# A change to a kernel

A Trainium2 kernel in Tile for eight cores. Each change is traced through the code before it is run; then its result is given, and at the end why.

## The inputs

From the reference program:

~~~python
kernel_name = 'mk_adaln_d1_jaxref_r4_ea2fef'
~~~

The reference program's inputs, by name, type and shape, before any split over the cores:

~~~text
L0_attn_x: bfloat16 [8, 512, 256]
L0_attn_ln_gamma: bfloat16 [256]
L0_attn_ln_beta: bfloat16 [256]
L0_attn_W_in: bfloat16 [1024, 256]
L0_attn_conv_w: bfloat16 [512, 1, 4]
L0_attn_conv_b: bfloat16 [512]
L0_attn_W_out: bfloat16 [256, 512]
L0_attn_A: bfloat16 [16, 16]
L0_attn_Bm: bfloat16 [16, 512]
L0_attn_Cm: bfloat16 [16, 512]
L0_ffn_w1: bfloat16 [8, 256, 1024]
L0_ffn_b1: bfloat16 [8, 1024]
L0_ffn_w2: bfloat16 [8, 1024, 256]
L0_ffn_b2: bfloat16 [8, 256]
L0_ffn_wr: bfloat16 [256, 8]
L0_ffn_br: bfloat16 [8]
L0_c: bfloat16 [8, 256]
L0_wmod: bfloat16 [256, 1536]
~~~

## The kernel

This version passes the check below. Parts that the changes do not touch are left out, as marked.

~~~python
import concourse.bass as bass
import concourse.tile as tile
from concourse import mybir
from concourse.libnrt import PhysicalAddress, get_dma_mask_from_physical, logical_to_physical_core_id
from concourse.kernels.custom_comms.operand import DstId, remote_transfer
BF = mybir.dt.bfloat16
FH = mybir.dt.float16
F32 = mybir.dt.float32
I32 = mybir.dt.int32
U32 = mybir.dt.uint32
ET = mybir.EngineType
OP = mybir.AluOpType
AF = mybir.ActivationFunctionType
AX = mybir.AxisListType
EPS = 1e-5
KEEP = set("""b1 erow slr x2 xh fin ident identh onesH iota_h pcol gsb mT c1T gT gb2 vals slot P gate ds4 b1T pcol_i vec ot_0 ot_1""".split()) | {
    f"w{m}_{e}" for m in (1, 2) for e in range(8)}
BLK = (0, 1, 4, 5)
CORES = ("core_a", "core_b", "hbm")
def input_shard_spec():
    return {
        "L0_attn_x": (CORES, None, None),
        "L0_c": (CORES, None),
    }
def kernel(tc, ins, outs):
# ... lines 26 to 30 left out
    with ExitStack() as ctx:
        cp = ctx.enter_context(tc.tile_pool(name="cp", bufs=1))
        every = cp.tile([128, 4, 8, 256], BF, name="every")
        actx = ExitStack()
        cur = {"p": cp}
        def T(name, shape, dt=F32):
            return (cp if name in KEEP else cur["p"]).tile(shape, dt, name=name)
        cur["p"] = actx.enter_context(tc.tile_pool(name="ap", bufs=1))
        wp = actx.enter_context(tc.tile_pool(name="wp", bufs=2))
# ... lines 40 to 45 left out
        wmod = T("wmod", [128, 2, 1536], BF)
        wmod_v = wmod_d[:, :].rearrange("(k p) n -> p k n", p=128)
        nc.sync.dma_start(out=wmod[:, :, 0:512], in_=wmod_v[:, :, 0:512])
        win = T("win", [128, 8, 256], BF)
        win_v = win_d[:, :].rearrange("(h p q) d -> p h q d", h=2, p=128)
# ... lines 51 to 53 left out
        nc.sync.dma_start(out=bm[:], in_=ins["L0_attn_Bm"][:, :])
        nc.sync.dma_start(out=wmod[:, :, 512:1536], in_=wmod_v[:, :, 512:1536])
        wout = T("wout", [128, 2, 512], BF)
        nc.sync.dma_start(out=wout[:], in_=wout_d[:, :].rearrange("(k p) i -> p k i", p=128))
        a_nat = T("a_nat", [16, 16], BF)
        convw = T("convw", [128, 4, 4], BF)
# ... lines 60 to 62 left out
        nc.sync.dma_start(out=vrow[0:16, :], in_=ins["L0_ffn_b2"][:, :].rearrange("e (k d) -> (e k) d", k=2))
        wr = T("wr", [128, 2, 8], BF)
        nc.sync.dma_start(out=wr[:], in_=ins["L0_ffn_wr"][:, :].rearrange("(k p) e -> p k e", p=128))
        cm = T("cm", [128, 512], BF)
        convb_h = T("convb_h", [128, 4], BF)
# ... lines 68 to 73 left out
        man = ctx.enter_context(tc.manual_schedule(engines={ET.PE, ET.DVE, ET.Activation, ET.Pool}))
        onesb = T("onesb", [128, 128], BF)
        nc.vector.memset(onesb[:], 1.0)
        onesf = T("onesf", [128, 128])
        nc.vector.memset(onesf[:], 1.0)
# ... lines 79 to 81 left out
        nc.scalar.activation(warm[:], onesf[0:1, 0:8], AF.Silu)
        ident = T("ident", [128, 128], BF)
        nc.gpsimd.affine_select(out=ident[:], in_=onesb[:], pattern=[[-1, 128]], compare_op=OP.is_equal,
                                fill=0.0, base=0, channel_multiplier=1)
        nc.gpsimd.dma_start(out=a_nat[:], in_=ins["L0_attn_A"][:, :])
        nc.gpsimd.dma_start(out=convw[:], in_=ins["L0_attn_conv_w"][:, :, :].rearrange("(p q) o k -> p q (o k)", p=128))
        sel = T("sel", [128, 128], BF)
        nc.gpsimd.affine_select(out=sel[:], in_=onesb[:], pattern=[[1, 128]], compare_op=OP.is_equal,
                                fill=0.0, base=-112, channel_multiplier=-1)
        pw_all = T("pw", [128, 9, 32])
# ... lines 92 to 101 left out
        mrow_b, m8row_b = T("mrow_b", [128, 144], BF), T("m8row_b", [128, 128], BF)
        br = T("br", [128, 8], BF)
        m64row_b = T("m64row_b", [128, 112], BF)
        for t_ in (pw_all[:], br[:], cm[:], mrow[:], m8row[:], m64row[:]):
            nc.vector.memset(t_, 0.0)
        for r_ in (mrow, m8row, m64row):
            nc.vector.tensor_copy(r_[0:16, 0:16], ident[0:16, 0:16])
        nc.gpsimd.dma_start(out=cm[0:16, :], in_=ins["L0_attn_Cm"][:, :])
        nc.gpsimd.dma_start(out=br[0:1, :], in_=ins["L0_ffn_br"][:].rearrange("(o e) -> o e", o=1))
        for t_ in (btl[:], state[:], hcar[:], mrow_b[:], m8row_b[:], m64row_b[:], xp[:, :, 0:3], c3[:], zbt[:, :, 0:112], z2[:, 0:112]):
            nc.vector.memset(t_, 0.0)
# ... lines 113 to 120 left out
        def rstd_of(var, name, between=()):
            between = list(between)
            def gap():
                if between:
                    between.pop(0)()
            n = var.shape[-1]
            ve, yi, t, r = T(name + "v", [128, n]), T(name + "i", [128, n], I32), T(name + "t", [128, n]), T(name, [128, n])
            nc.vector.tensor_scalar_add(ve[:], var, EPS)
# ... lines 129 to 134 left out
            nc.vector.scalar_tensor_tensor(out=t[:], in0=t[:], scalar=0.6122585141758884, in1=ve[:], op0=OP.mult, op1=OP.mult)
            gap()
            nc.vector.scalar_tensor_tensor(out=t[:], in0=t[:], scalar=-2.0429872213244833, in1=t[:], op0=OP.add, op1=OP.mult)
            gap()
            nc.vector.scalar_tensor_tensor(out=r[:], in0=t[:], scalar=1.8759771596373278, in1=y, op0=OP.add, op1=OP.mult)
            while between:
                gap()
            return r
        def stats(dst, src):
            st = wp.tile([128, 6], F32, name="bnst", bufs=4)
            nc.vector.bn_stats(out=st[:], in_=src)
            return lambda: nc.vector.bn_aggr(out=dst, in_=st[:])
        def gatefix(out, g, name):
            sg, ab = T(name + "s", list(g.shape)), T(name + "a", list(g.shape))
            nc.vector.tensor_scalar(out=sg[:], in0=g, scalar1=0.0, scalar2=2.0, op0=OP.is_ge, op1=OP.mult)
            nc.vector.scalar_tensor_tensor(out=ab[:], in0=g, scalar=-1.0, in1=g, op0=OP.mult, op1=OP.max)
            nc.vector.tensor_scalar_max(ab[:], ab[:], 0.25)
            nc.vector.scalar_tensor_tensor(out=out, in0=sg[:], scalar=-1.0, in1=ab[:], op0=OP.add, op1=OP.mult)
        with tc.tile_pool(name="pa", bufs=1, space=bass.MemoryType.PSUM) as pa:
            def MM():
                return pa.tile([128, 512], F32, name="mm", bufs=8)
            def TR():
                return MM()[:].bitcast(BF)[:, 0:512]
            def SM():
                return MM()[:, 0:128]
            wps = MM()
            def spin(n, after=None):
                if after is not None:
                    nc.tensor.matmul(wps[0:4, 0:4], after, after, start=True, stop=True)
                for _ in range(n):
                    nc.tensor.matmul(wps[:], ident[:], ident[:].unsqueeze(1).broadcast_to([128, 4, 128]), start=True, stop=True)
            S = T("S", [128, 2, 128], BF)
            Sf = T("Sf", [128, 2])
            Sc = T("Sc", [128, 2, 2], BF)
            def power(k):
                ps = SM()
                nc.tensor.matmul(ps[0:16, 0:16], pw[k - 1][:, 16:32], pw[k - 1][:, 0:16], start=True, stop=True)
                nc.tensor.matmul(ps[0:16, 16:32], pw[k - 1][:, 0:16], pw[k - 1][:, 16:32], start=True, stop=True)
                nc.scalar.copy(pw[k][0:16, :], ps[0:16, 0:32])
            def modmm(o, c0, w, start=True):
                for k in range(2):
                    nc.tensor.matmul(o, S[:, k, :], wmod[:, k, c0:c0 + w], start=(start and k == 0), stop=(k == 1))
            def row(r, k, have, take):
                ps = SM()
                nc.tensor.matmul(ps[0:16, 0:take * 16], pw[k][:, 0:16], r[:, 0:take * 16], start=True, stop=True)
                return lambda: nc.scalar.copy(r[0:16, have * 16:(have + take) * 16], ps[0:16, 0:take * 16])
            winT = T("winT", [128, 2, 8, 128], BF)
            def wint(hh, k):
                ps = TR()
                for q in range(4):
                    nc.tensor.transpose(ps[:, q * 128:(q + 1) * 128], win[:, hh * 4 + q, k * 128:(k + 1) * 128], ident[:])
                return lambda: nc.scalar.copy(winT[:, k, hh * 4:hh * 4 + 4, :].rearrange("p q n -> p (q n)"), ps[:])
            xT = T("xT", [128, 2, 512], BF)
            def xtr(k):
                ps = TR()
                for j in range(4):
                    nc.tensor.transpose(ps[:, j * 128:(j + 1) * 128], x[:, j, k * 128:(k + 1) * 128], ident[:])
                return lambda: nc.scalar.copy(xT[:, k, :], ps[:])
            mv1, mv2, mv3 = T("mv1", [128, 4, 2]), T("mv2", [128, 4, 2]), T("mv3", [128, 4, 2])
            sa, ca1, ga = modbc[:, 0, :], modbc[:, 1, :], modbc[:, 2, :]
            diag = T("diag", [128, 4, 128], BF)
            convwf = T("convwf", [128, 16])
            def mkdiag(lo, hi):
                for i in range(lo, hi):
                    nc.gpsimd.tensor_scalar(out=diag[:, i, :], in0=ident[:], scalar1=convwf[:, i:i + 1], scalar2=None, op0=OP.mult)
            spin(3)
            psca, pssa = MM(), MM()
            psc_ = MM()
            for k in range(2):
                nc.tensor.matmul(psc_[:, k * 128:(k + 1) * 128], c_row[0:1, k * 128:(k + 1) * 128], onesb[0:1, 0:128],
                                 start=True, stop=True)
            psA = TR()
            nc.tensor.transpose(psA[0:16, 0:16], a_nat[:], ident[0:16, 0:16])
            nc.tensor.matmul(psca[:, 0:256], o128[:], onesb[:].unsqueeze(1).broadcast_to([128, 2, 128]), start=True, stop=False)
            nc.scalar.activation(S[:], psc_[:, 0:256].rearrange("p (k n) -> p k n", k=2), AF.Silu)
            nc.scalar.copy(pw[0][0:16, 0:16], a_nat[:])
            nc.scalar.copy(pw[0][0:16, 16:32], psA[0:16, 0:16])
            nc.scalar.activation(Sf[:], psc_[:, 0:256:128], AF.Silu)
            nc.gpsimd.tensor_copy(Sc[:, :, 0], Sf[:])
            nc.gpsimd.tensor_sub(Sc[:, :, 1], Sf[:], Sc[:, :, 0])
            nc.gpsimd.tensor_copy(convwf[:], convw[:].rearrange("p q k -> p (q k)"))
            mkdiag(0, 4)
            spin(1)
            modmm(psca[:, 0:256], 256, 256, start=False)
            power(1)
            nc.scalar.copy(ca1, psca[:, 0:256])
# ... lines 221 to 231 left out
            def vmul(j):
                nc.vector.scalar_tensor_tensor(out=v[:, j, :], in0=x[:, j, :], scalar=mv1[:, j, 0:1], in1=ca1,
                                               op0=OP.subtract, op1=OP.mult)
            def hadd(j):
                nc.vector.scalar_tensor_tensor(out=h[:, j, :], in0=v[:, j, :], scalar=rs1[:, j:j + 1], in1=sa,
                                               op0=OP.mult, op1=OP.add)
            idle = lambda: None
            rs1 = rstd_of(mv1[:, :, 1], "rs1", [idle, idle, lambda: vmul(0), idle, lambda: vmul(1)])
            nc.vector.scalar_tensor_tensor(out=nb1[:], in0=mv1[:, :, 0], scalar=-1.0, in1=rs1[:], op0=OP.mult, op1=OP.mult)
# ... lines 241 to 253 left out
            w00 = wint(0, 0)
            spin(1)
            power(5)
            r3 = row(mrow, 3, 8, 1)
# ... lines 258 to 263 left out
            hadd(1)
            ag0 = stats(mv2[:, 0, :], h[:, 0, :])
            hadd(2)
            ag1 = stats(mv2[:, 1, :], h[:, 1, :])
            ag2 = stats(mv2[:, 2, :], h[:, 2, :])
            ag0()
            ag1()
            ag3 = stats(mv2[:, 3, :], h[:, 3, :])
            ag2()
            ag3()
            rs2 = rstd_of(mv2[:, :, 1], "rs2")
            nb2 = T("nb2", [128, 4])
            nc.vector.scalar_tensor_tensor(out=nb2[:, 3:4], in0=mv2[:, 3, 0:1], scalar=-1.0, in1=rs2[:, 3:4], op0=OP.mult, op1=OP.mult)
            hn = T("hn", [128, 4, 256], BF)
            for j in range(3):
                nc.vector.tensor_scalar(out=hn[:, j, :], in0=h[:, j, :], scalar1=mv2[:, j, 0:1], scalar2=rs2[:, j:j + 1],
                                        op0=OP.subtract, op1=OP.mult)
            w01 = wint(0, 1)
            spin(1)
            power(6)
            r8b = row(m8row, 5, 4, 4)
            nc.scalar.copy(m64row[0:16, 16:32], pw[6][0:16, 16:32])
            r8b()
            w01()
            w10 = wint(1, 0)
            spin(1)
            power(7)
            w10()
            w11 = wint(1, 1)
            psv = TR()
            nc.tensor.transpose(psv[:, 0:20], vrow[0:20, :], ident[0:20, 0:20])
            bmT = T("bmT", [128, 4, 16], BF)
            psb = TR()
            for q in range(4):
                nc.tensor.transpose(psb[:, q * 16:(q + 1) * 16], bm[:, q:512:4], ident[0:16, 0:16])
            power(8)
            nc.scalar.copy(vec[:], psv[:, 0:20])
            nc.scalar.copy(bmT[:].rearrange("p q s -> p (q s)"), psb[:, 0:64])
            psg = MM()
            modmm(psg[:, 0:256], 512, 256)
            nc.scalar.activation(hn[:, 3, :], h[:, 3, :], AF.Identity, bias=nb2[:, 3:4], scale=rs2[:, 3:4])
            psb2 = MM()
            for q in range(4):
                nc.tensor.matmul(psb2[0:16, 0:256], bmT[:, q, :], win[:, q, :], start=(q == 0), stop=(q == 3))
# ... lines 308 to 310 left out
            for k in (1, 0):
                for j in range(4):
                    nc.tensor.transpose(psx[k][:, j * 128:(j + 1) * 128], hn[:, j, k * 128:(k + 1) * 128], ident[:])
            gaf = T("gaf", [128, 256])
            nc.vector.tensor_scalar(out=xnT[:, 0, :], in0=psx[0][:], scalar1=gam[:, 0:1], scalar2=bet[:, 0:1], op0=OP.mult, op1=OP.add)
# ... lines 316 to 318 left out
            for k in range(2):
                ps = SM()
                nc.tensor.matmul(ps[:, 0:128], btl[:, k * 128:(k + 1) * 128], mrow[:, 0:128], start=True, stop=True)
                zc.append(ps)
            ra()
            for k in range(2):
                nc.scalar.copy(zbt[:, k, 112:240], zc[k][:, 0:128])
            gatefix(gaf[:], ga, "gfr")
            def xproj(q):
                ps = MM()
                for k in range(2):
                    nc.tensor.matmul(ps[:], winT[:, k, q, :], xnT[:, k, :], start=(k == 0), stop=(k == 1))
                nc.scalar.copy(xp[:, q, 3:515], ps[:])
# ... lines 332 to 334 left out
            def zproj(q):
                psz = MM()
                for k in range(2):
                    nc.tensor.matmul(psz[:], winT[:, k, 4 + q, :], xnT[:, k, :], start=(k == 0), stop=(k == 1))
                nc.scalar.activation(tz[:, q, :], psz[:], AF.Tanh, scale=0.5)
            def conv(q):
                psc = MM()
                for tap in range(4):
                    nc.tensor.matmul(psc[:], diag[:, q * 4 + tap, :], xp[:, q, tap:tap + 512], start=(tap == 0), stop=(tap == 3))
                nc.scalar.activation(xc[:, q, :], psc[:], AF.Silu, bias=convb[:, q:q + 1])
            def dconv(q):
                tp = [wp.tile([128, 512], BF, name=f"tp{i}", bufs=2) for i in range(4)]
                def taps():
                    for tap in range(4):
                        nc.vector.tensor_scalar(out=tp[tap][:], in0=xp[:, q, tap:tap + 512],
                                                scalar1=convwf[:, q * 4 + tap:q * 4 + tap + 1], scalar2=None, op0=OP.mult)
                def sums():
                    nc.vector.tensor_add(tp[0][:], tp[0][:], tp[1][:])
                    nc.vector.tensor_add(tp[2][:], tp[2][:], tp[3][:])
                    nc.vector.tensor_add(tp[0][:], tp[0][:], tp[2][:])
                return taps, sums, lambda: nc.scalar.activation(xc[:, q, :], tp[0][:], AF.Silu, bias=convb[:, q:q + 1])
            nc.gpsimd.tensor_copy(mrow_b[0:16, :], mrow[0:16, :])
            nc.gpsimd.tensor_copy(m8row_b[0:16, :], m8row[0:16, :])
# ... lines 358 to 373 left out
            s1 = T("s1", [128, 64], BF)
            ps = SM()
            n = 0
            for i in range(8):
# ... lines 378 to 380 left out
                    n += 1
            nc.scalar.copy(s1[:], ps[:, 0:64])
            ps2 = SM()
            nc.tensor.matmul(ps2[:, 0:128], sel[:], m8row_b[:], start=True, stop=True)
            nc.scalar.copy(z2[:, 112:240], ps2[:, 0:128])
            w11()
            xproj(2)
            z3 = T("z3", [128, 112], BF)
            ps3 = SM()
            nc.tensor.matmul(ps3[:, 0:112], sel[:], m64row_b[:], start=True, stop=True)
            nc.scalar.copy(z3[:], ps3[:, 0:112])
            s2 = T("s2", [128, 8], BF)
            ps = SM()
            for i in range(8):
                nc.tensor.matmul(ps[:, 0:8], z2[:, (7 - i) * 16:(7 - i) * 16 + 128], s1[:, i:64:8], start=(i == 0), stop=(i == 7))
            nc.scalar.copy(s2[:], ps[:, 0:8])
            a1()
            c1_()
            psT = SM()
            for c in range(12):
                for k in range(2):
                    nc.tensor.matmul(psT[:, c * 2:c * 2 + 2], wmod[:, k, c * 128:(c + 1) * 128], Sc[:, k, :], start=(k == 0), stop=(k == 1))
            ps = SM()
            for k in range(7):
                nc.tensor.matmul(ps[0:16, k + 1:8], z3[:, k * 16:(k + 1) * 16], s2[:, 0:7 - k], start=(k == 0), stop=(k == 6),
                                 skip_group_check=True)
            nc.scalar.copy(c3[0:16, 1:8], ps[0:16, 1:8])
            t3()
            mT = T("mT", [128, 12])
            nc.vector.reduce_sum(mT[:], psT[:, 0:24].rearrange("p (c v) -> p c v", v=2), axis=AX.X)
            saT, sbT = mT[:, 0:2], mT[:, 6:8]
            zproj(1)
            ps = SM()
            for jc in range(1, 8):
                nc.tensor.matmul(ps[0:16, jc * 8:(jc + 1) * 8], ident[:, (jc - 1) * 16:jc * 16], s2[:], start=(jc == 1), stop=False,
                                 skip_group_check=True)
            for jc in range(8):
                nc.tensor.matmul(ps[0:16, jc * 8:(jc + 1) * 8], m8row_b[:, jc * 16:(jc + 1) * 16], c3[:], start=False, stop=True,
                                 skip_group_check=True)
            nc.scalar.copy(hcar[0:16].rearrange("p c j -> p j c"), ps[0:16, 0:64].rearrange("p (j c) -> p j c", j=8))
            c1T = T("c1T", [128, 2, 2])
            nc.vector.tensor_scalar_add(c1T[:], mT[:].rearrange("p (a b k) -> p a b k", a=2, b=3)[:, :, 1, :], 1.0)
            ca1T, cb1T = c1T[:, 0, :], c1T[:, 1, :]
            gT = T("gT", [128, 2, 2])
            gatefix(gT[:], mT[:].rearrange("p (a b k) -> p a b k", a=2, b=3)[:, :, 2, :], "gfc")
            gaT, gbT = gT[:, 0, :], gT[:, 1, :]
            a3()
            zproj(3)
            c3_()
            dg = T("dg", [128, 2, 128], BF)
            for k in range(2):
                nc.gpsimd.tensor_scalar(out=dg[:, k, :], in0=ident[:], scalar1=gaT[:, k:k + 1], scalar2=0.5, op0=OP.mult, op1=OP.mult)
            def bc8(v):
                return v.unsqueeze(2).broadcast_to([128, 2, 8])
            C = T("C", [128, 2, 32])
            wg, wg2 = T("wg", [128, 2, 8]), T("wg2", [128, 2, 8])
            rA, rG = T("rA", [128, 2, 2, 32], BF), T("rG", [128, 2, 2, 8], BF)
            kc = T("kc", [128, 4, 8])
            nc.gpsimd.tensor_tensor(out=C[:, :, 0:8], in0=wr[:], in1=bc8(cb1T), op=OP.mult)
            nc.gpsimd.tensor_tensor(out=C[:, :, 24:32], in0=wr[:], in1=bc8(sbT), op=OP.mult)
            nc.gpsimd.tensor_tensor(out=wg[:], in0=C[:, :, 0:8], in1=bc8(gaT), op=OP.mult)
            nc.gpsimd.tensor_tensor(out=C[:, :, 8:16], in0=wg[:], in1=bc8(ca1T), op=OP.mult)
            nc.gpsimd.tensor_tensor(out=C[:, :, 16:24], in0=wg[:], in1=bc8(saT), op=OP.mult)
            nc.gpsimd.tensor_scalar(out=wg2[:], in0=wg[:], scalar1=0.5, scalar2=None, op0=OP.mult)
            nc.gpsimd.tensor_copy(rA[:, :, 0, :], C[:])
            nc.gpsimd.tensor_copy(rG[:, :, 0, :], wg2[:])
            nc.gpsimd.tensor_sub(rA[:, :, 1, :], C[:], rA[:, :, 0, :])
            nc.gpsimd.tensor_sub(rG[:, :, 1, :], wg2[:], rG[:, :, 0, :])
            t2()
            ps = MM()
            for j in range(8):
                nc.tensor.matmul(ps[0:16, j * 64:(j + 1) * 64], ident[:, j * 16:(j + 1) * 16], s1[:], start=(j == 0), stop=False,
                                 skip_group_check=True)
            for j in range(8):
                nc.tensor.matmul(ps[0:16, j * 64:(j + 1) * 64], mrow_b[:, (j + 1) * 16:(j + 2) * 16],
                                 hcar[:].rearrange("p c j -> p (c j)"), start=False, stop=True, skip_group_check=True)
            nc.scalar.copy(state[0:16].rearrange("p n j -> p j n"), ps[0:16, :].rearrange("p (j n) -> p j n", j=8))
            state_f = state[:].rearrange("p n j -> p (n j)")
            a2()
            conv(0)
            zproj(0)
            c2_()
            def gate(q):
                psy = MM()
                nc.tensor.matmul(psy[:], ident[:], xc[:, q, :], start=True, stop=False)
                nc.tensor.matmul(psy[:], cm[:, q:512:4], state_f, start=False, stop=True)
                nc.vector.scalar_tensor_tensor(out=yT[:, q, :], in0=tz[:, q, :], scalar=1.0, in1=psy[:], op0=OP.add, op1=OP.mult)
            woutT = T("woutT", [128, 4, 256], BF)
            def woutt(k):
                ps = MM()
                for q in range(4):
                    nc.tensor.matmul(ps[:, q * 128:(q + 1) * 128], wout[:, k, q:512:4], dg[:, k, :], start=True, stop=True)
                return lambda: nc.scalar.copy(woutT[:, :, k * 128:(k + 1) * 128], ps[:].rearrange("p (q n) -> p q n", q=4))
            gate(1)
            gate(3)
            zproj(2)
            wt0 = woutt(0)
            wt0()
            wt1 = woutt(1)
            wt1()
            nc.scalar.activation(warm[:], onesf[0:1, 0:8], AF.Gelu)
            gate(0)
            psk = SM()
            for v_ in range(2):
                for k in range(2):
                    nc.tensor.matmul(psk[:, 0:32], onesb[:], rA[:, k, v_, :], start=(k == 0 and v_ == 0), stop=False, skip_group_check=True)
            nc.tensor.matmul(psk[:, 24:32], onesb[:], br[:], start=False, stop=True, skip_group_check=True)
            psw = SM()
            for q in range(4):
                for k in range(2):
                    nc.tensor.matmul(psw[:, q * 16:(q + 1) * 16], wout[:, k, q:512:4], rG[:, k].rearrange("p v e -> p (v e)"),
                                     start=(k == 0), stop=(k == 1))
            gate(2)
            ww, wwb = T("ww", [128, 4, 8]), T("wwb", [128, 4, 2, 8], BF)
            XW = T("XW", [128, 4, 16])
            nc.vector.reduce_sum(ww[:], psw[:, 0:64].rearrange("p (q v e) -> p q e v", q=4, v=2), axis=AX.X)
            nc.scalar.copy(kc[:].rearrange("p a e -> p (a e)"), psk[:, 0:32])
            csum, csp, cst, lb = [kc[:, i, :].unsqueeze(1).broadcast_to([128, 4, 8]) for i in range(4)]
            iota_h = T("iota_h", [128, 512], FH)
            iota_i = T("iota_i", [128, 512], I32)
            pcol_i = T("pcol_i", [128, 4], I32)
            nc.gpsimd.iota(iota_i[:], pattern=[[1, 512]], base=0, channel_multiplier=0)
            nc.gpsimd.iota(pcol_i[:], pattern=[[128, 4]], base=0, channel_multiplier=1)
            before = T("before", [128, 128], BF)
            nc.gpsimd.affine_select(out=before[:], in_=onesb[:], pattern=[[1, 128]], compare_op=OP.is_gt,
                                    fill=0.0, base=0, channel_multiplier=-1)
            iota8 = T("iota8", [128, 8])
            pcol = T("pcol", [128, 4])
            identh = T("identh", [128, 128], FH)
            onesH = T("onesH", [128, 128], FH)
            nc.gpsimd.tensor_copy(iota8[:], iota_i[:, 0:8])
            nc.gpsimd.tensor_copy(iota_h[:], iota_i[:])
            nc.gpsimd.tensor_copy(pcol[:], pcol_i[:])
            nc.gpsimd.tensor_copy(onesH[:], onesb[:])
            nc.gpsimd.tensor_copy(identh[:], ident[:])
            gb2 = T("gb2", [128, 8, 2])
            for dt_ in range(2):
                nc.gpsimd.tensor_scalar(out=gb2[:, :, dt_], in0=vec[:, dt_:16:2], scalar1=gbT[:, dt_:dt_ + 1], scalar2=None, op0=OP.mult)
            nc.gpsimd.memset(b1[:], 0.0)
            nc.gpsimd.dma_start(out=b1[0:8, :], in_=ins["L0_ffn_b1"][:, :])
            gsb = T("gsb", [128, 2, 1024], BF)
            nc.gpsimd.memset(gsb[:, :, 512:1024], 0.0)
            ots = [T(f"ot_{i}", [128, 2, 512], BF) for i in range(2)]
            for o in ots:
                nc.gpsimd.memset(o[:], 0.0)
            erow = T("erow", [128, 8, 512], BF)
            nc.gpsimd.tensor_copy(erow[:], ident[:, 0:8].unsqueeze(2).broadcast_to([128, 8, 512]))
            def tok(v):
                return v.unsqueeze(2).broadcast_to([128, 4, 8])
            px = [MM(), MM()]
            psl = SM()
            pxj = [px[j // 2][:, (j % 2) * 256:(j % 2) * 256 + 256] for j in range(4)]
            def outp(j, q):
                nc.tensor.matmul(pxj[j], yT[:, q, j * 128:(j + 1) * 128], woutT[:, q, :], start=(q == 1 and j % 2 == 0), stop=False,
                                 skip_group_check=True)
            psX = SM()
            for j in range(4):
                for k in range(2):
                    nc.tensor.matmul(psX[:, j * 32:(j + 1) * 32].rearrange("p (v e) -> p v e", v=2), xT[:, k, j * 128:(j + 1) * 128], rA[:, k, :, 0:16],
                                     start=(k == 0), stop=(k == 1))
            nc.vector.reduce_sum(XW[:], psX[:].rearrange("p (j v e) -> p j e v", j=4, v=2), axis=AX.X)
            nc.vector.tensor_copy(wwb[:, :, 0, :], ww[:])
            nc.vector.tensor_sub(wwb[:, :, 1, :], ww[:], wwb[:, :, 0, :])
            LA, Lt = T("LA", [128, 4, 8]), T("Lt", [128, 4, 8])
            nc.vector.tensor_tensor(out=LA[:], in0=csp, in1=tok(mv1[:, :, 0]), op=OP.mult)
            nc.vector.tensor_tensor(out=Lt[:], in0=XW[:, :, 0:8], in1=cst, op=OP.add)
            nc.vector.tensor_sub(LA[:], XW[:, :, 8:16], LA[:])
            nc.vector.tensor_tensor(out=LA[:], in0=LA[:], in1=tok(rs1[:]), op=OP.mult)
            nc.vector.tensor_add(LA[:], LA[:], Lt[:])
            for q in (1, 3, 0):
                for j in range(4):
                    outp(j, q)
            for j in range(4):
                nc.tensor.matmul(pxj[j], ident[:], xga[:, j, :], start=False, stop=False, skip_group_check=True)
            for j2 in (0, 2):
                for j in (j2, j2 + 1):
                    outp(j, 2)
            for j in range(4):
                for q in range(4):
                    nc.tensor.matmul(psl[:, j * 16:(j + 1) * 16], yT[:, q, j * 128:(j + 1) * 128],
                                     wwb[:, q].rearrange("p v e -> p (v e)"), start=(q == 0), stop=(q == 3))
            ag = [stats(mv3[:, j, :], pxj[j]) for j in range(2)]
            spin(2)
            ag += [stats(mv3[:, j, :], pxj[j]) for j in range(2, 4)]
            for f in ag:
# ... lines 566 to 569 left out
            Lm = T("Lm", [128, 4, 8])
            spin(3, mv3[:].rearrange("p j v -> p (j v)")[:, 0:4])
            rs3 = rstd_of(mv3[:, :, 1], "rs3", [
                lambda: nc.vector.reduce_sum(Lt[:], psl[:, 0:64].rearrange("p (j v e) -> p j e v", j=4, v=2), axis=AX.X),
                lambda: nc.vector.tensor_tensor(out=Lm[:], in0=csum, in1=tok(mv3[:, :, 0]), op=OP.mult),
                lambda: nc.vector.tensor_add(LA[:], LA[:], Lt[:]),
                lambda: None,
                lambda: nc.vector.tensor_sub(LA[:], LA[:], Lm[:]),
            ])
            spin(1, rs3[:])
            nb3 = T("nb3", [128, 4])
            nc.vector.tensor_tensor(out=LA[:], in0=LA[:], in1=tok(rs3[:]), op=OP.mult)
            nc.vector.scalar_tensor_tensor(out=nb3[:], in0=mv3[:, :, 0], scalar=-1.0, in1=rs3[:], op0=OP.mult, op1=OP.mult)
            nc.vector.tensor_tensor(out=lg[:], in0=LA[:], in1=lb, op=OP.add)
            spin(2, lg[:, 0, 0:4])
            for j in range(4):
                nc.scalar.activation(xh[:, j, :], pxj[j], AF.Identity, bias=nb3[:, j:j + 1], scale=rs3[:, j:j + 1])
            mx, ix = T("mx", [128, 4, 8]), T("ix", [128, 4, 8], U32)
            for j in range(4):
                nc.vector.max(mx[:, j, :], lg[:, j, :])
            for j in range(4):
                nc.vector.max_index(ix[:, j, :], mx[:, j, :], lg[:, j, :])
            oc = T("oc", [128, 4, 16], BF)
            i8b = iota8[:].unsqueeze(1).broadcast_to([128, 4, 8])
            ixb = ix[:, :, 0].unsqueeze(2).broadcast_to([128, 4, 8])
            nc.vector.tensor_tensor(out=oc[:, :, 0:8], in0=i8b, in1=ixb, op=OP.is_equal)
            nc.vector.tensor_tensor(out=oc[:, :, 8:16], in0=i8b, in1=ixb, op=OP.is_gt)
            psr, pst = SM(), SM()
            for i in range(4):
                nc.tensor.matmul(psr[:, 0:32], onesb[:], oc[:, i, 8:16].unsqueeze(1).broadcast_to([128, 4, 8]), start=(i == 0), stop=False,
                                 skip_group_check=True)
            for i in range(3):
                nc.tensor.matmul(psr[:, (i + 1) * 8:32], onesb[:], oc[:, i, 0:8].unsqueeze(1).broadcast_to([128, 3 - i, 8]),
                                 start=False, stop=False, skip_group_check=True)
            nc.tensor.matmul(psr[:, 0:32].rearrange("p (j e) -> p j e", j=4), before[:], oc[:, :, 0:8], start=False, stop=True,
                             skip_group_check=True)
            for j in range(4):
                nc.tensor.matmul(pst[:, 0:16], onesb[:], oc[:, j, :], start=(j == 0), stop=(j == 3))
            b1T = T("b1T", [128, 4, 8])
            psB = TR()
            for n, i in enumerate(BLK):
                nc.tensor.transpose(psB[:, n * 128:(n + 1) * 128], b1[:, i * 128:(i + 1) * 128], ident[:])
            nc.scalar.copy(b1T[:], psB[:].rearrange("p (n e) -> p n e", n=4)[:, :, 0:8])
            sl3 = T("sl3", [128, 4, 8])
# ... lines 614 to 616 left out
            slr = T("slr", [128, 512], FH)
            nc.vector.reduce_sum(slot[:], sl3[:], axis=AX.X)
            nc.vector.tensor_scalar_max(vals[:, 0:8], pst[0:1, 0:8], 48.0)
            nc.vector.tensor_copy(vals[:, 8:16], pst[0:1, 8:16])
            P = T("P", [128, 4, 512], BF)
            for j in range(4):
                nc.vector.tensor_scalar(out=P[:, j, :], in0=iota_h[:], scalar1=slot[:, j:j + 1], scalar2=None, op0=OP.is_equal)
            why = "counts of 512 tokens computed on this core"
            def counts(eng, *shape):
                _, v = nc.values_load_multi_w_load_instructions(vals[0:1, 0:8], engines=[eng.engine], min_val=48, max_val=512,
                                                                skip_runtime_bounds_check_because=why)
                def setup(e):
                    eng.move_shape([eng.shape_register(e)], [[(1, v[e]), *shape]])
                    if eng is nc.scalar and e >= 2:
                        eng.move_shape([eng.shape_register(8 + e)], [[(1, v[e]), (1, 1), (1, 1), (1, 1)]])
                for e in range(2 if eng is nc.scalar else 8):
                    setup(e)
                return setup
            _, vb = nc.values_load_multi_w_load_instructions(vals[0:1, 8:16], engines=[ET.DVE], min_val=0, max_val=512,
                                                             skip_runtime_bounds_check_because=why)
# ... lines 637 to 639 left out
            for j in range(4):
                nc.vector.tensor_scalar(out=ds4[:, j, :], in0=identh[:], scalar1=slot[:, j:j + 1], scalar2=None, op0=OP.mult)
            pg = [MM(), MM(), MM(), MM()]
            pieces = [(0, 0, 512), (1, 0, 256), (1, 256, 128), (1, 384, 128)]
            for i, (k, c, w) in enumerate(pieces):
# ... lines 645 to 657 left out
        cur["p"] = ctx.enter_context(tc.tile_pool(name="mp", bufs=1, reuse_waits="tile"))
        wp = ctx.enter_context(tc.tile_pool(name="wm", bufs=2, reuse_waits="tile"))
        OT = [T(f"OT{i}", [128, 1024], BF) for i in range(2)]
        PT = T("PT", [128, 4, 512], BF)
        with tc.tile_pool(name="pm", bufs=1, space=bass.MemoryType.PSUM) as pm:
            def W(dt=F32):
                return pm.tile([128, 2, 512], F32, name="w", bufs=3)
            def Q():
                return pm.tile([128, 512], F32, name="q", bufs=2)
            hms, ges = {}, {}
            def window(e):
                ges[e] = wp.tile([128, 2, 512], BF, name="ge", bufs=3)
                nc.vector.tensor_copy(ges[e][:], gsb[:, :, bass.ds(vb[e], 512)])
            def up(e, lo, hi):
# ... lines 672 to 675 left out
                if lo == 0:
                    hms[e] = wp.tile([128, 8, 512], BF, name="hm", bufs=2)
# ... lines 678 to 740 left out
            O = T("O", [128, 4, 256], BF)
# ... lines 742 to 766 left out
                def route(src_logical, dst_logical):
                    node = arm.node_id_4 & 1
                    a = logical_to_physical_core_id(src_logical % 128, node, trn_type="TRN2")
                    b = logical_to_physical_core_id(dst_logical % 128, node, trn_type="TRN2")
                    return PhysicalAddress.from_phys(b), get_dma_mask_from_physical(a, b)
# ... lines 772 to 786 left out
~~~

## The check

Each version is built for the chip and then run in the instruction-level simulator with its race detector on. The run must end, and the outputs must be finite and agree with the reference within bounds. A version can fail by a data race, a semaphore race, a deadlock, NaN or inf, wrong values, a read of memory that it has not written, or a refusal by the build. The simulator fills memory that was never written with NaN and refuses most reads of bytes that still belong to an earlier tile. Tile gives a tile its slot at its first write; tiles of one tag take their slots in the order in which the code first writes them, while other ready work may be reordered; a deadlock over slots is found when the kernel is built. The race detector takes semaphore waits and drains, with what follows from them, as order. Queue order serves between TensorE's matmuls and transposes, except in the row-tile case below; on another engine it does not order a compute instruction's write after an earlier compute instruction's read, whatever the distance. It also counts as data races, when nothing orders them, two engines on one PSUM bank and 32-partition quadrant, reads included; two matmuls from different row tiles of one tiling mode into one bank and quadrant; and two Pool instructions in which different Q7 cores both read or both write the same 16 partitions, the cores being counted from each operand's start partition. A wait on an engine's compute instruction covers its earlier compute instructions. Most reads of SBUF or PSUM bytes last written under another tensor's name are refused, padding included.

## Change 1, to the kernel above

~~~diff
--- before.py
+++ after.py
@@ -150,6 +150,13 @@
             nc.vector.scalar_tensor_tensor(out=ab[:], in0=g, scalar=-1.0, in1=g, op0=OP.mult, op1=OP.max)
             nc.vector.tensor_scalar_max(ab[:], ab[:], 0.25)
             nc.vector.scalar_tensor_tensor(out=out, in0=sg[:], scalar=-1.0, in1=ab[:], op0=OP.add, op1=OP.mult)
+        def gatefix_pool(out, g, name):
+            sg, ab = T(name + "s", list(g.shape)), T(name + "a", list(g.shape))
+            nc.gpsimd.tensor_scalar(out=sg[:], in0=g, scalar1=0.0, scalar2=2.0, op0=OP.is_ge, op1=OP.mult)
+            nc.gpsimd.tensor_scalar(out=sg[:], in0=sg[:], scalar1=1.0, scalar2=None, op0=OP.subtract)
+            nc.gpsimd.tensor_tensor(out=ab[:], in0=sg[:], in1=g, op=OP.mult)
+            nc.gpsimd.tensor_scalar(out=ab[:], in0=ab[:], scalar1=0.25, scalar2=None, op0=OP.max)
+            nc.gpsimd.tensor_tensor(out=out, in0=sg[:], in1=ab[:], op=OP.mult)
         with tc.tile_pool(name="pa", bufs=1, space=bass.MemoryType.PSUM) as pa:
             def MM():
                 return pa.tile([128, 512], F32, name="mm", bufs=8)
@@ -279,14 +286,45 @@
                 nc.vector.tensor_scalar(out=hn[:, j, :], in0=h[:, j, :], scalar1=mv2[:, j, 0:1], scalar2=rs2[:, j:j + 1],
                                         op0=OP.subtract, op1=OP.mult)
             w01 = wint(0, 1)
-            spin(1)
+            psT = SM()
+            for c in range(12):
+                for k in range(2):
+                    nc.tensor.matmul(psT[:, c * 2:c * 2 + 2], wmod[:, k, c * 128:(c + 1) * 128], Sc[:, k, :], start=(k == 0), stop=(k == 1))
+            psTs = T("psTs", [128, 24])
+            nc.scalar.copy(psTs[:], psT[:, 0:24])
+            mT = T("mT", [128, 12])
+            nc.gpsimd.tensor_add(mT[:], psTs[:, 0:24:2], psTs[:, 1:24:2])
+            saT, sbT = mT[:, 0:2], mT[:, 6:8]
+            c1T = T("c1T", [128, 2, 2])
+            nc.gpsimd.tensor_scalar_add(c1T[:], mT[:].rearrange("p (a b k) -> p a b k", a=2, b=3)[:, :, 1, :], 1.0)
+            ca1T, cb1T = c1T[:, 0, :], c1T[:, 1, :]
+            gT = T("gT", [128, 2, 2])
+            gatefix_pool(gT[:], mT[:].rearrange("p (a b k) -> p a b k", a=2, b=3)[:, :, 2, :], "gfc")
+            gaT, gbT = gT[:, 0, :], gT[:, 1, :]
+            dg = T("dg", [128, 2, 128], BF)
+            for k in range(2):
+                nc.gpsimd.tensor_scalar(out=dg[:, k, :], in0=ident[:], scalar1=gaT[:, k:k + 1], scalar2=0.5, op0=OP.mult, op1=OP.mult)
+            def bc8(v):
+                return v.unsqueeze(2).broadcast_to([128, 2, 8])
+            C = T("C", [128, 2, 32])
+            wg, wg2 = T("wg", [128, 2, 8]), T("wg2", [128, 2, 8])
+            rA, rG = T("rA", [128, 2, 2, 32], BF), T("rG", [128, 2, 2, 8], BF)
+            nc.gpsimd.tensor_tensor(out=C[:, :, 0:8], in0=wr[:], in1=bc8(cb1T), op=OP.mult)
+            nc.gpsimd.tensor_tensor(out=C[:, :, 24:32], in0=wr[:], in1=bc8(sbT), op=OP.mult)
+            nc.gpsimd.tensor_tensor(out=wg[:], in0=C[:, :, 0:8], in1=bc8(gaT), op=OP.mult)
+            nc.gpsimd.tensor_tensor(out=C[:, :, 8:16], in0=wg[:], in1=bc8(ca1T), op=OP.mult)
+            nc.gpsimd.tensor_tensor(out=C[:, :, 16:24], in0=wg[:], in1=bc8(saT), op=OP.mult)
+            nc.gpsimd.tensor_scalar(out=wg2[:], in0=wg[:], scalar1=0.5, scalar2=None, op0=OP.mult)
+            nc.gpsimd.tensor_copy(rA[:, :, 0, :], C[:])
+            nc.gpsimd.tensor_copy(rG[:, :, 0, :], wg2[:])
+            nc.gpsimd.tensor_sub(rA[:, :, 1, :], C[:], rA[:, :, 0, :])
+            nc.gpsimd.tensor_sub(rG[:, :, 1, :], wg2[:], rG[:, :, 0, :])
             power(6)
             r8b = row(m8row, 5, 4, 4)
             nc.scalar.copy(m64row[0:16, 16:32], pw[6][0:16, 16:32])
             r8b()
             w01()
             w10 = wint(1, 0)
-            spin(1)
             power(7)
             w10()
             w11 = wint(1, 1)
@@ -396,19 +434,26 @@
             nc.scalar.copy(s2[:], ps[:, 0:8])
             a1()
             c1_()
-            psT = SM()
-            for c in range(12):
+            psK = MM()
+            psk, psw, psX = psK[:, 0:32], psK[:, 32:96], psK[:, 96:224]
+            for v_ in range(2):
                 for k in range(2):
-                    nc.tensor.matmul(psT[:, c * 2:c * 2 + 2], wmod[:, k, c * 128:(c + 1) * 128], Sc[:, k, :], start=(k == 0), stop=(k == 1))
+                    nc.tensor.matmul(psk[:, 0:32], onesb[:], rA[:, k, v_, :], start=(k == 0 and v_ == 0), stop=False, skip_group_check=True)
+            nc.tensor.matmul(psk[:, 24:32], onesb[:], br[:], start=False, stop=True, skip_group_check=True)
+            for q in range(4):
+                for k in range(2):
+                    nc.tensor.matmul(psw[:, q * 16:(q + 1) * 16], wout[:, k, q:512:4], rG[:, k].rearrange("p v e -> p (v e)"),
+                                     start=(k == 0), stop=(k == 1))
+            for j in range(4):
+                for k in range(2):
+                    nc.tensor.matmul(psX[:, j * 32:(j + 1) * 32].rearrange("p (v e) -> p v e", v=2), xT[:, k, j * 128:(j + 1) * 128], rA[:, k, :, 0:16],
+                                     start=(k == 0), stop=(k == 1))
             ps = SM()
             for k in range(7):
                 nc.tensor.matmul(ps[0:16, k + 1:8], z3[:, k * 16:(k + 1) * 16], s2[:, 0:7 - k], start=(k == 0), stop=(k == 6),
                                  skip_group_check=True)
             nc.scalar.copy(c3[0:16, 1:8], ps[0:16, 1:8])
             t3()
-            mT = T("mT", [128, 12])
-            nc.vector.reduce_sum(mT[:], psT[:, 0:24].rearrange("p (c v) -> p c v", v=2), axis=AX.X)
-            saT, sbT = mT[:, 0:2], mT[:, 6:8]
             zproj(1)
             ps = SM()
             for jc in range(1, 8):
@@ -417,35 +462,12 @@
             for jc in range(8):
                 nc.tensor.matmul(ps[0:16, jc * 8:(jc + 1) * 8], m8row_b[:, jc * 16:(jc + 1) * 16], c3[:], start=False, stop=True,
                                  skip_group_check=True)
+            kxw = T("kxw", [128, 224])
             nc.scalar.copy(hcar[0:16].rearrange("p c j -> p j c"), ps[0:16, 0:64].rearrange("p (j c) -> p j c", j=8))
-            c1T = T("c1T", [128, 2, 2])
-            nc.vector.tensor_scalar_add(c1T[:], mT[:].rearrange("p (a b k) -> p a b k", a=2, b=3)[:, :, 1, :], 1.0)
-            ca1T, cb1T = c1T[:, 0, :], c1T[:, 1, :]
-            gT = T("gT", [128, 2, 2])
-            gatefix(gT[:], mT[:].rearrange("p (a b k) -> p a b k", a=2, b=3)[:, :, 2, :], "gfc")
-            gaT, gbT = gT[:, 0, :], gT[:, 1, :]
+            nc.scalar.copy(kxw[:], psK[:, 0:224])
             a3()
             zproj(3)
             c3_()
-            dg = T("dg", [128, 2, 128], BF)
-            for k in range(2):
-                nc.gpsimd.tensor_scalar(out=dg[:, k, :], in0=ident[:], scalar1=gaT[:, k:k + 1], scalar2=0.5, op0=OP.mult, op1=OP.mult)
-            def bc8(v):
-                return v.unsqueeze(2).broadcast_to([128, 2, 8])
-            C = T("C", [128, 2, 32])
-            wg, wg2 = T("wg", [128, 2, 8]), T("wg2", [128, 2, 8])
-            rA, rG = T("rA", [128, 2, 2, 32], BF), T("rG", [128, 2, 2, 8], BF)
-            kc = T("kc", [128, 4, 8])
-            nc.gpsimd.tensor_tensor(out=C[:, :, 0:8], in0=wr[:], in1=bc8(cb1T), op=OP.mult)
-            nc.gpsimd.tensor_tensor(out=C[:, :, 24:32], in0=wr[:], in1=bc8(sbT), op=OP.mult)
-            nc.gpsimd.tensor_tensor(out=wg[:], in0=C[:, :, 0:8], in1=bc8(gaT), op=OP.mult)
-            nc.gpsimd.tensor_tensor(out=C[:, :, 8:16], in0=wg[:], in1=bc8(ca1T), op=OP.mult)
-            nc.gpsimd.tensor_tensor(out=C[:, :, 16:24], in0=wg[:], in1=bc8(saT), op=OP.mult)
-            nc.gpsimd.tensor_scalar(out=wg2[:], in0=wg[:], scalar1=0.5, scalar2=None, op0=OP.mult)
-            nc.gpsimd.tensor_copy(rA[:, :, 0, :], C[:])
-            nc.gpsimd.tensor_copy(rG[:, :, 0, :], wg2[:])
-            nc.gpsimd.tensor_sub(rA[:, :, 1, :], C[:], rA[:, :, 0, :])
-            nc.gpsimd.tensor_sub(rG[:, :, 1, :], wg2[:], rG[:, :, 0, :])
             t2()
             ps = MM()
             for j in range(8):
@@ -480,21 +502,11 @@
             wt1()
             nc.scalar.activation(warm[:], onesf[0:1, 0:8], AF.Gelu)
             gate(0)
-            psk = SM()
-            for v_ in range(2):
-                for k in range(2):
-                    nc.tensor.matmul(psk[:, 0:32], onesb[:], rA[:, k, v_, :], start=(k == 0 and v_ == 0), stop=False, skip_group_check=True)
-            nc.tensor.matmul(psk[:, 24:32], onesb[:], br[:], start=False, stop=True, skip_group_check=True)
-            psw = SM()
-            for q in range(4):
-                for k in range(2):
-                    nc.tensor.matmul(psw[:, q * 16:(q + 1) * 16], wout[:, k, q:512:4], rG[:, k].rearrange("p v e -> p (v e)"),
-                                     start=(k == 0), stop=(k == 1))
             gate(2)
             ww, wwb = T("ww", [128, 4, 8]), T("wwb", [128, 4, 2, 8], BF)
             XW = T("XW", [128, 4, 16])
-            nc.vector.reduce_sum(ww[:], psw[:, 0:64].rearrange("p (q v e) -> p q e v", q=4, v=2), axis=AX.X)
-            nc.scalar.copy(kc[:].rearrange("p a e -> p (a e)"), psk[:, 0:32])
+            nc.vector.reduce_sum(ww[:], kxw[:, 32:96].rearrange("p (q v e) -> p q e v", q=4, v=2), axis=AX.X)
+            kc = kxw[:, 0:32].rearrange("p (a e) -> p a e", a=4)
             csum, csp, cst, lb = [kc[:, i, :].unsqueeze(1).broadcast_to([128, 4, 8]) for i in range(4)]
             iota_h = T("iota_h", [128, 512], FH)
             iota_i = T("iota_i", [128, 512], I32)
@@ -533,12 +545,7 @@
             def outp(j, q):
                 nc.tensor.matmul(pxj[j], yT[:, q, j * 128:(j + 1) * 128], woutT[:, q, :], start=(q == 1 and j % 2 == 0), stop=False,
                                  skip_group_check=True)
-            psX = SM()
-            for j in range(4):
-                for k in range(2):
-                    nc.tensor.matmul(psX[:, j * 32:(j + 1) * 32].rearrange("p (v e) -> p v e", v=2), xT[:, k, j * 128:(j + 1) * 128], rA[:, k, :, 0:16],
-                                     start=(k == 0), stop=(k == 1))
-            nc.vector.reduce_sum(XW[:], psX[:].rearrange("p (j v e) -> p j e v", j=4, v=2), axis=AX.X)
+            nc.vector.reduce_sum(XW[:], kxw[:, 96:224].rearrange("p (j v e) -> p j e v", j=4, v=2), axis=AX.X)
             nc.vector.tensor_copy(wwb[:, :, 0, :], ww[:])
             nc.vector.tensor_sub(wwb[:, :, 1, :], ww[:], wwb[:, :, 0, :])
             LA, Lt = T("LA", [128, 4, 8]), T("Lt", [128, 4, 8])
~~~

### Trace

1. The diff, in order.
 - A new helper `gatefix_pool`: five Pool instructions on two tiles named `gfcs` and `gfca`.
 - After `w01 = wint(0, 1)`: one `spin(1)` goes. In come `psT` (a `mm` PSUM tile), `psTs` [128,24], an ACT copy, and the chain `mT`, `c1T`, `gT`, `dg`, `C`, `wg`, `wg2`, `rA`, `rG` on Pool.
 - A second `spin(1)`, before `power(7)`, goes.
 - After `c1_()`: the old `psT` block gives way to one bank `psK` with `psk` at 0:32, `psw` at 32:96 and `psX` at 96:224.
 - The DVE `mT`, `c1T` and `gT` lines go. `kxw` [128,224] comes in with an ACT copy after the `hcar` copy.
 - The old Pool block and the tile `kc` go.
 - The late `psk`, `psw` and `psX` tiles go. `ww`, `kc` and `XW` now come from `kxw`.

2. Arithmetic of `gatefix_pool`. For g = 0.1: is_ge gives 1, times 2 is 2, minus 1 is 1; ab = 0.1, max 0.25 gives 0.25; out = 0.25. For g = -3: sg = 0, then -1; ab = 3; out = -3. For g = 0: sg = 1 and out = 0.25. The old helper gives (sg-1)*max(|g|, 0.25), which yields 0.25, -3 and 0.25. The values agree.

3. Can Pool take these operands? The Trainium skill forbids Pool any PSUM operand. `mT` is formed by `nc.gpsimd.tensor_add(mT[:], psTs[:, 0:24:2], psTs[:, 1:24:2])`, and `psTs` is SBUF, filled by `nc.scalar.copy(psTs[:], psT[:, 0:24])`. Columns 0,2,..,22 and 1,3,..,23 give 12 pairs, c = 0 to 11, matching the old sum over v. `g` is a view of `mT`, [128,2,2]; `sg` and `ab` take that shape. No Pool operand is in PSUM.

4. Do the Pool instructions race with each other? Every operand starts at partition 0 and spans 128, so each core meets only its own 16 partitions in writer and reader. The in-place `sg` and `ab` writes are tracked tile accesses, for which Tile issues the waits. The crossings include ACT to Pool at `psTs` and Pool to PE at `rA`, `rG`, `dg`; both go through tracked tiles.

5. Are the inputs of the early block written by then? `wmod` is filled by two DMAs at the top, columns 0:512 and 512:1536; c = 0 reads 0:128, c = 6 reads 768:896, c = 11 reads 1408:1536, all inside. `Sc` columns 0 and 1 are written by Pool before `mkdiag(0, 4)`. `wr` is loaded by a sync DMA. `ident` precedes. `mT`, `c1T`, `gT` and `dg` are each allocated and written once, ahead of every printed use: `woutt` reads `dg` later and `gb2` reads `gbT` later.

6. PSUM slots at the early block. Tag `mm` has 8. Visible holders there: `wps` (used by `spin` to the end) and the `wint(0, 1)` tile, whose copy `w01()` comes later. `psT` adds one and is freed by its ACT copy, which stands before the copies of `power(6)` and `r8b`. Could ACT be stuck ahead of that copy? It waits only on work that precedes it in the code. The visible peak is then `wps`, `w01`, `psT`, `power(6)` and `r8b`, five of eight even if nothing were freed. Lines 241 to 253 and 258 to 263 are left out, so a further holder there cannot be counted; the visible deferred closures do not suggest three.

7. Is there a cycle through Pool? Pool waits for `psTs`, thus for PE `psT`, thus for `wmod` and `Sc`. `Sc` was written by Pool earlier in its stream. PE later waits for `rA`, `rG` only at `psK`, after the Pool block. Pool's next work (`mrow_b`, `m8row_b` copies) comes after and needs only ACT results from earlier code. No backward edge appears.

8. The shared bank `psK`: does `start=True` of one group spoil another? The Trainium skill says `first_mm` clears the written bits over the whole 2 KiB bank in the quadrants written, not the data, so groups open together that each use `start=True` would lose sums.
 - `psk`: first matmul (v_=0, k=0) starts, three more add on 0:32, then `br` adds on 24:32. It is complete before `psw`.
 - `psw`: q=0 is k=0 start, k=1 add on 32:48; q=1 on 48:64; q=3 on 80:96. Each start clears bits, while the finished columns keep their data.
 - `psX`: j=0 on 96:128, j=3 on 192:224, again two matmuls each, back to back.
 No group is resumed after another's start. TensorE matmuls complete in program order by the skill, so the sums stand. The mix of `skip_group_check=True` for `psk` with checked groups in the same bank is the only odd point: the last `psk` matmul carries `stop=True` but covers 24:32 only. If the skipped matmuls are untracked, nothing is pending when `psw` starts.

9. Does `psX` now read `xT` too early? `xT` is written by the closures of `xtr`, whose calls are not printed. The code from the new `psK` block to the old `psX` place is printed in full and contains no `xtr` call. The old place was correct, so both copies stand before the new place. `br` has its memset and DMA at the top; `wout` is a sync load; `rA` columns 0:32 come from all four `C` pieces, which cover 0:8, 8:16, 16:24 and 24:32.

10. Reading `psK`. `nc.scalar.copy(kxw[:], psK[:, 0:224])` takes 32 + 64 + 128 = 224 columns, all written. PE's later matmuls go to other tiles, and two live tiles never share a bank. `psK` is held over the `c3` tile, `zproj(1)` and the `hcar` tile: with `wps`, five slots.

11. Later reads of `kxw`. `ww` uses 32:96 as (q v e) = 4*2*8 = 64. `XW` uses 96:224 as (j v e) = 4*2*16 = 128. `kc` is 0:32 as 4 by 8, so `csum`, `csp`, `cst` and `lb` keep their order. All these DVE reads are SBUF, and only `csum` and `lb` outlive the start of `rstd_of`; they end at `lg`, before the pool changes over. `kxw` is in the `ap` pool with one buffer and one write, so nothing overwrites it.

12. Names and space. `psk`, `psw` and `psX` are not used as tiles elsewhere in print. The growth is 896 + 96 bytes less 128 for `kc` per partition before padding; the total cannot be formed. The removed spins write only `wps`, which nothing reads.

13. Weighing. The riskiest access is the three groups in `psK`; it is closed by each group ending before the next `start=True`, and by the copy after all of them. The early `xT` read closes on the fully printed stretch. What stays open is unseen slot holders and the group checker, neither of which shows a fault. The forecast is a pass.

Verdict before the run: it passes the check (chance of passing: 86 in 100).

### Result

The version passed the check.

## Why change 1 passed

A near version read memory that it had not written, or went out of bounds:

~~~text
concourse.bass_interp.WorkerFailure: Worker process crashed during simulation: 1 (exit code 1), 2 (exit code 1), 3 (exit code 1), 4 (exit code 1), 5 (exit code 1), 6 (exit code 1), 7 (exit code 1), 8 (exit code 1)
Worker 1 raised RuntimeError: Attempt to read data for psum tensor mm_614 (id: 44) accessed memory that's potentially conflicting with
- mm_564 (line 162, id: 38)
(The other workers' errors are in this exception's `raised`, and on stderr.)
~~~

From that version to this one:

~~~diff
--- before.py
+++ after.py
@@ -436,5 +436,5 @@
             c1_()
             psK = MM()
-            psk, psw, psX = psK[:, 0:32], psK[:, 32:96], psK[:, 128:256]
+            psk, psw, psX = psK[:, 0:32], psK[:, 32:96], psK[:, 96:224]
             for v_ in range(2):
                 for k in range(2):
@@ -463,7 +463,7 @@
                 nc.tensor.matmul(ps[0:16, jc * 8:(jc + 1) * 8], m8row_b[:, jc * 16:(jc + 1) * 16], c3[:], start=False, stop=True,
                                  skip_group_check=True)
-            kxw = T("kxw", [128, 256])
+            kxw = T("kxw", [128, 224])
             nc.scalar.copy(hcar[0:16].rearrange("p c j -> p j c"), ps[0:16, 0:64].rearrange("p (j c) -> p j c", j=8))
-            nc.scalar.copy(kxw[:], psK[:, 0:256])
+            nc.scalar.copy(kxw[:], psK[:, 0:224])
             a3()
             zproj(3)
@@ -546,5 +546,5 @@
                 nc.tensor.matmul(pxj[j], yT[:, q, j * 128:(j + 1) * 128], woutT[:, q, :], start=(q == 1 and j % 2 == 0), stop=False,
                                  skip_group_check=True)
-            nc.vector.reduce_sum(XW[:], kxw[:, 128:256].rearrange("p (j v e) -> p j e v", j=4, v=2), axis=AX.X)
+            nc.vector.reduce_sum(XW[:], kxw[:, 96:224].rearrange("p (j v e) -> p j e v", j=4, v=2), axis=AX.X)
             nc.vector.tensor_copy(wwb[:, :, 0, :], ww[:])
             nc.vector.tensor_sub(wwb[:, :, 1, :], ww[:], wwb[:, :, 0, :])
~~~

The place that could most easily have broken is the one bank that three groups now share, `psK`, and the single copy that empties it, `nc.scalar.copy(kxw[:], psK[:, 0:224])`.

The copy may read only columns that this tile's own matmuls wrote. The line `psk, psw, psX = psK[:, 0:32], psK[:, 32:96], psK[:, 96:224]` keeps that right: `psk` fills 32 columns, `psw` four times 16, `psX` four times 32, together 224 with no gap. Each group ends before the next `start=True`, so the cleared bits cost no sum.

The near version put `psX` at 128:256 and copied 0:256. Nothing wrote columns 96:128 of `psK` under that name. The message reports a read of psum tensor `mm_614` whose bytes conflict with `mm_564`. Both are `mm` tiles, so the read met bytes last written under an older tile of that tag. The message names no line for `mm_614`, but `psK` is the only PSUM tile that the differing lines touch, and with those lines changed the error is gone, so `mm_614` is `psK`. The rule, that most reads of bytes last written under another tensor's name are refused, comes from the check's text and the message. The 32 columns read there feed none of `kc`, `ww` or `XW`, so the numbers would have been unaffected; no run on a chip is shown.

The trace in hindsight. The forecast was right. Step 10 decided it: "32 + 64 + 128 = 224 columns, all written", with step 8 showing that no group in the bank resumes after another's start. Recounted, both hold, and step 11's slices 0:32, 32:96 and 96:224 match them. Two steps are wrong or incomplete in a detail that leaves their conclusions standing. Step 7 says that the `mrow_b` and `m8row_b` copies need only ACT results, but DVE wrote columns 0:16 of `mrow` and `m8row` and the memsets of both targets; that too stands in earlier code. Step 4's list of crossings is not complete: Pool also reads `wr`, which a sync DMA loads, as step 5 notes. Step 6 rested partly on left-out lines for slot holders, and step 9 on unprinted `xtr` calls, argued from the old place of `psX`; the pass settles both for the build and simulator. The open doubt about the group checker and the mixed `skip_group_check=True` is settled likewise. Step 13 ranked the bank's groups as the riskiest access; the near run shows that the copy's range was the sharper edge.

To carry over. When several small PSUM results are packed into one tile and emptied by one copy, add up the columns each matmul writes and check that the copied range has no gap left from the bank's earlier tile.
